# Column layout of the value operands and the attention accumulators in both attention stages: ones columns moved behind the high values, accumulator stride narrowed

A Trainium2 kernel in raw Bass, reviewed for correctness before it was run.

## The reference

~~~python
import numpy as np
import jax
import jax.numpy as jnp
def _softmax(x, axis=-1):
    return jax.nn.softmax(x, axis=axis)
def _gelu(x):
    return jax.nn.gelu(x, approximate=True)
def _silu(x):
    return jax.nn.silu(x)
def _sigmoid(x):
    return jax.nn.sigmoid(x)
def _layernorm(x, axis=-1, eps=1e-05):
    m = jnp.mean(x, axis=axis, keepdims=True)
    v = jnp.var(x, axis=axis, keepdims=True)
    return (x - m) / jnp.sqrt(v + eps)
def _scatter_add(tgt, idx, src, axis=0):
    return tgt.at[idx].add(src)
def _segment_sum(src, seg, n):
    return jax.ops.segment_sum(src, seg, n)
kernel_name = 'mk_hybrid_d1_jaxref_r8_fc5d6f'
def setup_inputs(seed: int=0):
    np.random.seed(seed)
    _w = jnp.asarray
    def _L0_attn_a_setup():
        import jax, jax.numpy as jnp
        import numpy as np
        H, HD, D = (16, 64, 128)
        SCALE = HD ** (-0.5)
        TEMP = 1.0
        EPS = 1e-05
        key = jax.random.key(seed)
        ks = jax.random.split(key, 10)
        B, N = (2, 256)
        lim = 1.0 / np.sqrt(D)
        def lin(k, out_d, in_d):
            k1, k2 = jax.random.split(k)
            W = jax.random.uniform(k1, (out_d, in_d), jnp.float32, -lim, lim)
            b = jax.random.uniform(k2, (out_d,), jnp.float32, -lim, lim)
            return (W, b)
        Wq, bq = lin(ks[0], H * HD, D)
        Wk, bk = lin(ks[1], H * HD, D)
        Wv, bv = lin(ks[2], H * HD, D)
        Wo, bo = lin(ks[3], D, H * HD)
        return {'x': jax.random.normal(ks[4], (B, N, D), jnp.float32), 'adaptive_scale': jnp.ones((H,), jnp.float32), 'Wq': Wq, 'bq': bq, 'Wk': Wk, 'bk': bk, 'Wv': Wv, 'bv': bv, 'Wo': Wo, 'bo': bo, 'gamma': jnp.ones((D,), jnp.float32), 'beta': jnp.zeros((D,), jnp.float32)}
    _L0_attn_a_in = _L0_attn_a_setup()
    def _L0_attn_b_setup():
        import jax, jax.numpy as jnp
        import numpy as np
        INF_APPROX = 1e+30
        ROTARY_BASE = 10000.0
        D_HEAD = 128
        def _rope(x, base=ROTARY_BASE):
            _, length, _, width = x.shape
            half = width // 2
            positions = jnp.arange(length, dtype=x.dtype)
            dims = jnp.arange(half, dtype=x.dtype)
            ang_freqs = jnp.power(base, -dims / half)
            radians = positions[:, None] * ang_freqs[None, :]
            cos = jnp.cos(radians)[None, :, None, :]
            sin = jnp.sin(radians)[None, :, None, :]
            even, odd = jnp.split(x, 2, axis=-1)
            return jnp.concatenate([even * cos - odd * sin, even * sin + odd * cos], axis=-1)
        key = jax.random.key(seed)
        k1, k2, k3, k4, k5 = jax.random.split(key, 5)
        B, T, M, H, D = (2, 512, 128, 8, 128)
        n_layer = 24
        x = jax.random.normal(k1, (B, T, M), dtype=jnp.float32)
        std_qkv = M ** (-0.5)
        std_o = (M * 2 * n_layer) ** (-0.5)
        w_aq = jnp.zeros((M, H, D), dtype=jnp.float32)
        w_ak = std_qkv * jax.random.normal(k3, (M, H, D), dtype=jnp.float32)
        w_av = std_qkv * jax.random.normal(k4, (M, H, D), dtype=jnp.float32)
        w_ao = std_o * jax.random.normal(k5, (H, D, M), dtype=jnp.float32)
        return {'x': x, 'w_aq': w_aq, 'w_ak': w_ak, 'w_av': w_av, 'w_ao': w_ao}
    _L0_attn_b_in = _L0_attn_b_setup()
    def _L0_ffn_setup():
        import jax, jax.numpy as jnp
        import numpy as np
        HIDDEN = 128
        INTER = 512
        key = jax.random.key(seed)
        k1, k2, k3, k4, k5 = jax.random.split(key, 5)
        hidden_states = jax.random.normal(k1, (4, 256, HIDDEN), dtype=jnp.float32)
        W1 = jax.random.normal(k2, (HIDDEN, INTER), dtype=jnp.float32) * (1.0 / np.sqrt(HIDDEN))
        b1 = jax.random.normal(k3, (INTER,), dtype=jnp.float32) * 0.02
        W2 = jax.random.normal(k4, (INTER, HIDDEN), dtype=jnp.float32) * (1.0 / np.sqrt(INTER))
        b2 = jax.random.normal(k5, (HIDDEN,), dtype=jnp.float32) * 0.02
        return {'hidden_states': hidden_states, 'W1': W1, 'b1': b1, 'W2': W2, 'b2': b2}
    _L0_ffn_in = _L0_ffn_setup()
    _d = {'L0_attn_a_x': _L0_attn_a_in['x'], 'L0_attn_a_adaptive_scale': _L0_attn_a_in['adaptive_scale'], 'L0_attn_a_Wq': _L0_attn_a_in['Wq'], 'L0_attn_a_bq': _L0_attn_a_in['bq'], 'L0_attn_a_Wk': _L0_attn_a_in['Wk'], 'L0_attn_a_bk': _L0_attn_a_in['bk'], 'L0_attn_a_Wv': _L0_attn_a_in['Wv'], 'L0_attn_a_bv': _L0_attn_a_in['bv'], 'L0_attn_a_Wo': _L0_attn_a_in['Wo'], 'L0_attn_a_bo': _L0_attn_a_in['bo'], 'L0_attn_a_gamma': _L0_attn_a_in['gamma'], 'L0_attn_a_beta': _L0_attn_a_in['beta'], 'L0_attn_b_w_aq': _L0_attn_b_in['w_aq'], 'L0_attn_b_w_ak': _L0_attn_b_in['w_ak'], 'L0_attn_b_w_av': _L0_attn_b_in['w_av'], 'L0_attn_b_w_ao': _L0_attn_b_in['w_ao'], 'L0_ffn_W1': _L0_ffn_in['W1'], 'L0_ffn_b1': _L0_ffn_in['b1'], 'L0_ffn_W2': _L0_ffn_in['W2'], 'L0_ffn_b2': _L0_ffn_in['b2']}
    _x0 = _d['L0_attn_a_x']
    _d['L0_attn_a_x'] = jax.random.normal(jax.random.fold_in(jax.random.key(seed), 1), (1, 2048, 128), dtype=_x0.dtype)
    del _x0
    return _d
def reference(L0_attn_a_x, L0_attn_a_adaptive_scale, L0_attn_a_Wq, L0_attn_a_bq, L0_attn_a_Wk, L0_attn_a_bk, L0_attn_a_Wv, L0_attn_a_bv, L0_attn_a_Wo, L0_attn_a_bo, L0_attn_a_gamma, L0_attn_a_beta, L0_attn_b_w_aq, L0_attn_b_w_ak, L0_attn_b_w_av, L0_attn_b_w_ao, L0_ffn_W1, L0_ffn_b1, L0_ffn_W2, L0_ffn_b2):
    def _L0_attn_a_ref(x, adaptive_scale, Wq, bq, Wk, bk, Wv, bv, Wo, bo, gamma, beta):
        import jax, jax.numpy as jnp
        import numpy as np
        H, HD, D = (16, 64, 128)
        SCALE = HD ** (-0.5)
        TEMP = 1.0
        EPS = 1e-05
        B, N, _ = x.shape
        Q = (x @ Wq.T + bq).reshape(B, N, H, HD)
        K = (x @ Wk.T + bk).reshape(B, N, H, HD)
        V = (x @ Wv.T + bv).reshape(B, N, H, HD)
        scores = jnp.einsum('bnhd,bmhd->bhnm', Q, K)
        scores = scores * (SCALE * adaptive_scale)[None, :, None, None] / TEMP
        w = jax.nn.softmax(scores, axis=-1)
        attn = jnp.einsum('bhnm,bmhd->bnhd', w, V).reshape(B, N, H * HD)
        y = x + (attn @ Wo.T + bo)
        mu = jnp.mean(y, axis=-1, keepdims=True)
        var = jnp.var(y, axis=-1, keepdims=True)
        return (y - mu) / jnp.sqrt(var + EPS) * gamma + beta
    def _L0_attn_b_ref(x, w_aq, w_ak, w_av, w_ao):
        import jax, jax.numpy as jnp
        import numpy as np
        INF_APPROX = 1e+30
        ROTARY_BASE = 10000.0
        D_HEAD = 128
        def _rope(x, base=ROTARY_BASE):
            _, length, _, width = x.shape
            half = width // 2
            positions = jnp.arange(length, dtype=x.dtype)
            dims = jnp.arange(half, dtype=x.dtype)
            ang_freqs = jnp.power(base, -dims / half)
            radians = positions[:, None] * ang_freqs[None, :]
            cos = jnp.cos(radians)[None, :, None, :]
            sin = jnp.sin(radians)[None, :, None, :]
            even, odd = jnp.split(x, 2, axis=-1)
            return jnp.concatenate([even * cos - odd * sin, even * sin + odd * cos], axis=-1)
        B, T, M = x.shape
        q = jnp.einsum('btm,mhd->bthd', x, w_aq)
        k = jnp.einsum('btm,mhd->bthd', x, w_ak)
        v = jnp.einsum('btm,mhd->bthd', x, w_av)
        q = _rope(q)
        k = _rope(k)
        s = jnp.einsum('bihd,bjhd->bhij', q, k) / D_HEAD
        i = jnp.arange(T)[:, None]
        j = jnp.arange(T)[None, :]
        mask = (i < j).astype(x.dtype)[None, None, :, :]
        s = s - jnp.asarray(INF_APPROX, x.dtype) * mask
        p = jax.nn.softmax(s, axis=-1)
        o = jnp.einsum('bhij,bjhd->bihd', p, v)
        r = jnp.einsum('bihd,hdm->bim', o, w_ao)
        return r
    def _L0_ffn_ref(hidden_states, W1, b1, W2, b2):
        import jax, jax.numpy as jnp
        import numpy as np
        HIDDEN = 128
        INTER = 512
        h = jax.nn.relu(jnp.einsum('bsh,hi->bsi', hidden_states, W1) + b1)
        return jnp.einsum('bsi,ih->bsh', h, W2) + b2
    x = L0_attn_a_x
    x = x + _L0_attn_a_ref(_layernorm(x, axis=-1), L0_attn_a_adaptive_scale, L0_attn_a_Wq, L0_attn_a_bq, L0_attn_a_Wk, L0_attn_a_bk, L0_attn_a_Wv, L0_attn_a_bv, L0_attn_a_Wo, L0_attn_a_bo, L0_attn_a_gamma, L0_attn_a_beta)
    x = x + _L0_ffn_ref(_layernorm(x, axis=-1), L0_ffn_W1, L0_ffn_b1, L0_ffn_W2, L0_ffn_b2)
    x = x + _L0_attn_b_ref(_layernorm(x, axis=-1), L0_attn_b_w_aq, L0_attn_b_w_ak, L0_attn_b_w_av, L0_attn_b_w_ao)
    x = x + _L0_ffn_ref(_layernorm(x, axis=-1), L0_ffn_W1, L0_ffn_b1, L0_ffn_W2, L0_ffn_b2)
    return x
_drawn_inputs = setup_inputs
def setup_inputs(seed=0):
    import zlib
    import numpy as np
    out = dict(_drawn_inputs(seed))
    spreads = {'L0_attn_a_adaptive_scale': (1.0, 0.6),
     'L0_attn_a_gamma': (1.0, 0.2),
     'L0_attn_a_beta': (0.0, 0.1),
     'L0_attn_b_w_aq': (0.0, 0.8)}
    factors = {'L0_attn_a_Wq': 3.882,
     'L0_attn_a_bq': 8.0,
     'L0_attn_a_Wk': 3.829,
     'L0_attn_a_bk': 64.0,
     'L0_attn_a_Wv': 3.165,
     'L0_attn_b_w_ak': 8.0,
     'L0_ffn_b1': 5.075,
     'L0_ffn_b2': 3.446,
     'L0_attn_a_bo': 3.263}
    for name, (base, spread) in spreads.items():
        noise = np.random.default_rng([zlib.crc32(name.encode()), seed]).standard_normal(out[name].shape)
        drawn = base * np.exp(spread * noise) if base else spread * noise
        out[name] = jnp.asarray(drawn.astype(out[name].dtype))
    for name, factor in factors.items():
        out[name] = (out[name] * factor).astype(out[name].dtype)
    return out
~~~

## The kernel before

This version passed the check below.

Parts that the change does not touch are left out, as marked.

~~~python
from contextlib import ExitStack
import numpy as np
import concourse.bass as bass
from concourse import mybir
F32 = mybir.dt.float32
F32R = mybir.dt.float32r
F16 = mybir.dt.float16
I32 = mybir.dt.int32
ALU = mybir.AluOpType
ACT = mybir.ActivationFunctionType
X_AXIS = mybir.AxisListType.X
P = 128
T = 2048
D = 128
TILES = T // P
BLK = 512
BLOCKS = T // BLK
BT = BLK // P
EPS = 1e-5
HA, DA = 16, 64
SCALE_A = DA ** -0.5
ITER_A = HA // 2
UNITS_A = 2 * BLOCKS
STEPS_A = TILES // 2
G_A = UNITS_A * STEPS_A
SLOTS_A = 4
LAG_A = 3
PR_SLOTS = 3
HEAD_STEPS = (0, 4)
MOVES = 6
RINGS_A = 3
WV_AT = 2 * DA
WCOL = WV_AT + DA
V1_AT = 2
V2_AT = V1_AT + DA
VCOL = V2_AT + DA
HB, DB = 8, 128
V1B_AT = 2
V2B_AT = V1B_AT + DB
VB = V2B_AT + DB
ITER_B = HB // 2
UNITS_B = 2 * BLOCKS
MASKED = -65504.0
MASK_UNIT = 2.0 ** 15
LAG_B = 2
SLOTS_B = 4
PR_SLOTS_B = 3
INTER = 512
CH = INTER // P
SETTLE = [("y", 0), ("y", 1), ("y", 2), ("x", 0), ("x", 1), ("y", 3), ("x", 2), ("x", 3)]
SLOTS_LN = 8
LIFT = float(np.log(2.0 ** 8))
ROW_UNIT = 2.0 ** 15
LIFT_B = float(np.log(2.0 ** 4))
OUT_A = 3 * HB
SCALES_B = 3 * HB + 1
def steps_b(qb):
    return BT * (qb + 1)
G_B = 2 * sum(steps_b(q) for q in range(BLOCKS))
def ring_items_a(ul, step, first, last):
    hs, qb = divmod(ul, BLOCKS)
    ahead, at = (1, 2 * step + 4) if step < 6 else (2, 2 * step - 12)
    items = []
    if first and (ul, step) == (3, 3):
        items += [("total",)]
    if not (last and ul + ahead >= UNITS_A):
        items += [("max", ahead, at), ("max", ahead, at + 1)]
    if step == 6 and not (last and ul + 1 == UNITS_A):
        items += [("rows", 1)]
    if ((ul - 1) % UNITS_A) // BLOCKS == 1 and not (first and ul == 0):
# ... lines 71 to 77 left out
PLAN_B = [
# ... lines 79 to 103 left out
SETTLED_STEPS = (7, 9)
ITEMS_OF_PLAN_B = plan_items_b()
# ... lines 106 to 123 left out
RING_A = count_items(ring_items_a, UNITS_A, lambda ul: STEPS_A)
RING_A_LAST = count_items(ring_items_a, UNITS_A, lambda ul: STEPS_A, last=True)
LEAD_A = BLOCKS + 2 + 16 + 1 + 4
ROWS_LEAD = BLOCKS + 16
VALUES_LEAD = (ROWS_LEAD + 1, ROWS_LEAD + 4)
MAX_LEAD = (ROWS_LEAD + 2, ROWS_LEAD + 3, ROWS_LEAD + 5, ROWS_LEAD + 6)
PROJECT_AT = (0, 4, 9, 14)
VALUES_AT = (8, 13, 18, 19)
ROWS_LEAD_B = 5 * BLOCKS + BT
LEAD_B = ROWS_LEAD_B + 1 + 2 * BT + 1
SKIP = 2
END_A = LEAD_A - SKIP + 1 + (ITER_A - 1) * RING_A + RING_A_LAST + 2
# ... lines 136 to 145 left out
ITEMS_A = number_items_a()
# ... lines 147 to 151 left out
PLACES_B = [(it, ul, step) for it in range(ITER_B) for ul in range(UNITS_B) for step in range(steps_b(ul % BLOCKS))]
# ... lines 153 to 164 left out
ITEMS_B, ROWS_OF_B, VALUES_OF_B, END_B = number_items_b()
# ... lines 166 to 176 left out
def build(nc, x, adaptive_scale, Wq, bq, Wk, bk, Wv, bv, Wo, bo, gamma, beta,
          w_aq, w_ak, w_av, w_ao, W1, b1, W2, b2, rope_cos, rope_sin, out):
    ctx = ExitStack()
    with ctx:
        def sb(name, shape, dt=F32):
            return ctx.enter_context(nc.sbuf_tensor(name, shape, dt))
        def pb(name, shape):
            return ctx.enter_context(nc.psum_tensor(name, shape, F32))
        def sem(name):
            return ctx.enter_context(nc.semaphore(name))
        X = sb("X", [P, TILES, D])
        XN = sb("XN", [P, TILES, D])
        XNT = sb("XNT", [P, T])
        VP = sb("VP", [P, 2, TILES, VCOL], F16)
        PAB = sb("PAB", [P, TILES * VB])
        PBUF = sb("PBUF", [P, 3 * 2 * BLK])
        WHB = sb("WHB", [P, HB, 3 * DB], F16)
        WLB = sb("WLB", [P, HB, 3 * DB], F16)
# ... lines 195 to 204 left out
        WOH = sb("WOH", [P, 8, D], F16)
        WOL = sb("WOL", [P, 8, D], F16)
        RAW = sb("RAW", [P, 4 * HA * DA])
        PR = sb("PR", [P, 2, 2 * BLK])
        VF = sb("VF", [P, 2, BLK])
        F = sb("F", [P, 2, BLK])
        HS = sb("HS", [P, BLOCKS, BLK], F16)
        LS = sb("LS", [P, BLOCKS, BLK], F16)
# ... lines 213 to 224 left out
        AT = sb("AT", [P, BLK])
        ATH = sb("ATH", [P, BLK], F16)
        ATL = sb("ATL", [P, BLK], F16)
        AB = sb("AB", [P, BT, DB])
        SHARED = sb("SHARED", [P, max(HA * WCOL + HA + 8 * D + T, 2 * T + HB * D)])
# ... lines 230 to 260 left out
        MROW = sb("MROW", [P, 2, BLK], F16)
# ... lines 262 to 266 left out
        WH, WL = (SHARED[:, i * HA * WCOL // 2:(i + 1) * HA * WCOL // 2].bitcast(F16).rearrange(
            "p (h c) -> p h c", c=WCOL) for i in range(2))
        QKB = SHARED[:, HA * WCOL:HA * WCOL + HA]
# ... lines 270 to 272 left out
        XH, XL = XNT[:, 0:T // 2].bitcast(F16), XNT[:, T // 2:T].bitcast(F16)
        COS = SHARED[:, 0:T]
        SIN = SHARED[:, T:2 * T]
        WAO = SHARED[:, 2 * T:2 * T + HB * D].rearrange("p (h c) -> p h c", c=D)
        WQKB = RAW[:, 0:HB * 2 * DB].rearrange("p (h a c) -> p h a c", a=2, c=DB)
        WVB = RAW[:, HB * 2 * DB:HB * 3 * DB].rearrange("p (h c) -> p h c", c=DB)
        half_ab = SLOTS_A * BLK
        PA = PAB[:, 0:half_ab].bitcast(F16).rearrange("p (s q) -> p s q", s=SLOTS_A)
        PB = PAB[:, half_ab:2 * half_ab].bitcast(F16).rearrange("p (s q) -> p s q", s=SLOTS_A)
        VBS = PAB[:, :].bitcast(F16).rearrange("p (a t c) -> p a t c", a=2, c=VB)
        w_scaled = PAB[:, half_ab:2 * half_ab].rearrange("p (h c) -> p h c", c=P)
        bv_wide = PAB[:, 0:8 * P].rearrange("p (j c) -> p j c", c=P)
        PRA = [PR[:, 0, :], PR[:, 1, :], VF[:, :, :].rearrange("p a q -> p (a q)")]
        PRB = [PR[:, 0, 0:BLK], PR[:, 0, BLK:2 * BLK], PBUF[:, 4 * BLK:5 * BLK]]
        PAH = PBUF[:, 0:2 * BLK].bitcast(F16).rearrange("p (s q) -> p s q", s=SLOTS_B)
        PAL = PBUF[:, 2 * BLK:4 * BLK].bitcast(F16).rearrange("p (s q) -> p s q", s=SLOTS_B)
        SWAP = PR[:, 1, :].rearrange("p (s q) -> p s q", s=2)
        HSF = HS[:, :, :].rearrange("p a q -> p (a q)").bitcast(F32).rearrange("p (s q) -> p s q", s=2)
        F_LEAD = [F[:, 0, :], F[:, 1, :], VF[:, 0, :], VF[:, 1, :]]
        SWAP_LEAD = [SWAP[:, 0, :], SWAP[:, 1, :], HSF[:, 0, :], HSF[:, 1, :]]
        HID = [VP[:, :, :, :].rearrange("p a t c -> p (a t c)")[:, 0:2 * CH * BLK].bitcast(F32),
               PAB[:, 0:CH * BLK]]
        HID = [h.rearrange("p (j q) -> p j q", j=CH) for h in HID]
        mask_raw = F[:, 0, 0:2 * P].rearrange("p (a c) -> p a c", a=2)
        ST = [pb(f"ST{i}", [P, 2 * BLK]) for i in range(2)]
        RING = [pb(f"RING{i}", [P, BLK]) for i in range(2)]
        OO = pb("OO", [P, 2 * BLK])
        O = [OO[:, 0:BLK], OO[:, BLK:2 * BLK]]
        RING3 = [RING[0], RING[1], O[1]]
        QUARTER = [ST[i // 2][:, (i % 2) * BLK:(i % 2 + 1) * BLK] for i in range(4)]
        SB = [QUARTER[0], QUARTER[1]]
        OB = [(O[0], QUARTER[2]), (O[1], QUARTER[2])]
        TURN_B = [O[0], QUARTER[0], QUARTER[1], O[0]]
# ... lines 306 to 449 left out
        def _(pool):
            tick = [0]
            def link(ins):
                tick[0] += 1
                ins.then_inc(pchain, 1)
                pool.wait_ge(pchain, tick[0])
            link(pool.memset(ident[:, :], 0.0))
            pool.affine_select(out=ident[:, :], in_=ident[:, :], compare_op=ALU.not_equal, fill=1.0, base=0,
                               pattern=[[-1, P]], channel_multiplier=1).then_inc(consts, 1)
            link(pool.memset(mask_raw, 0.0))
            pool.affine_select(out=mask_raw[:, 0, :], in_=mask_raw[:, 0, :], compare_op=ALU.is_ge, fill=MASKED,
                               base=0, pattern=[[-1, P]], channel_multiplier=1)
            pool.affine_select(out=mask_raw[:, 1, :], in_=mask_raw[:, 1, :], compare_op=ALU.is_ge, fill=MASKED,
                               base=0, pattern=[[1, P]], channel_multiplier=-1).then_inc(consts, 1)
            link(pool.memset(rowmask[:, :, :], 0.0))
            pool.affine_select(out=rowmask[:, :, :], in_=rowmask[:, :, :], compare_op=ALU.not_equal,
                               fill=1.0 / ROW_UNIT, base=0, pattern=[[-1, BT], [0, P]], channel_multiplier=1).then_inc(consts, 1)
            pool.memset(MROW[:, :, :], 0.0)
            link(pool.memset(row_units[:, :], 0.0))
            pool.memset(row_units[0:BT, :], ROW_UNIT)
            pool.wait_ge(zeros_set, 1)
            for i in range(2):
                ins = pool.memset(KL16[i][0:BT, :], ROW_UNIT)
            ins.then_inc(consts, 1)
            pool.memset(VP[:, :, :, 0:V1_AT], 1.0).then_inc(ones_set, 1)
            for i in range(4):
                pool.wait_ge(wh_ready, i + 1)
                pool.tensor_tensor(WL[:, i * 4:i * 4 + 4, 0:P], w_scaled[:, i * 4:i * 4 + 4, :],
                                   WH[:, i * 4:i * 4 + 4, 0:P], ALU.subtract).then_inc(wl_ready, 1)
            pool.wait_ge(vw_in, 48)
            pool.wait_ge(vscale_ready, 2)
            pool.wait_ge(qk_summed, 2)
            pool.tensor_tensor(bv_wide, bv_col[:, :].unsqueeze(2).broadcast_to((P, 8, P)),
                               vup[:, 0:1].unsqueeze(2).broadcast_to((P, 8, P)), ALU.mult).then_inc(bv_ready, 1)
            def p_low(step, g):
                pool.wait_ge(sa.exps, g + 1)
                wait(pool, sa.pv, g - SLOTS_A + 1)
                s = step % SLOTS_A
                pool.tensor_tensor(PB[:, s, :], PRA[g % PR_SLOTS], PA[:, s, :], ALU.subtract
                                   ).then_inc(p_low_ready, 1)
            pool.wait_ge(bo_ready, 1)
            pool.wait_ge(xnt_put, BLOCKS)
            pool.tensor_tensor(XN[:, :, :], XN[:, :, :], bo_b[:, :].unsqueeze(1).broadcast_to((P, TILES, D)),
                               ALU.add).then_inc(xbo, 1)
            pool.tensor_tensor(X[:, :, :], X[:, :, :], beta_b[:, :].unsqueeze(1).broadcast_to((P, TILES, D)),
                               ALU.add).then_inc(xbo, 1)
            for g in range(ITER_A * G_A):
                u, step = divmod(g, STEPS_A)
                p_low(step, g)
            def scale_weights_b(head):
                pool.wait_ge(b_scaled, 1)
                pool.tensor_tensor(wb_tmp[:, head % 2, 0:2 * DB].rearrange("p (a c) -> p a c", c=DB),
                                   WQKB[:, head, :, :],
                                   b_up[:, 2 * head:2 * head + 2].unsqueeze(2).broadcast_to((P, 2, DB)), ALU.mult)
                at = 2 * HB + head
                pool.tensor_tensor(wb_tmp[:, head % 2, 2 * DB:3 * DB], WVB[:, head, :],
                                   b_up[:, at:at + 1].broadcast_to((P, DB)), ALU.mult).then_inc(wb_put, 1)
            def low_weights_b(head):
                pool.wait_ge(wb_high, head + 1)
# ... lines 509 to 520 left out
            def add_b2(r, b):
                pool.wait_ge(xn_ready, (1 + 2 * r) * BLOCKS + b + 1)
                a = X[:, b * BT:(b + 1) * BT, :]
                pool.tensor_tensor(a, a, b2_b[:, :].unsqueeze(1).broadcast_to((P, BT, D)), ALU.add).then_inc(xb2, 1)
            half = DB // 2
            pool.wait_ge(wb_low, 1)
            for part, src in enumerate((WHB, WLB)):
                two = src[:, 0, 0:2 * DB].rearrange("p (a c) -> p a c", c=DB)
                pool.tensor_copy(swapped_b[:, part, :, 0:half], two[:, :, half:DB])
                pool.tensor_copy(swapped_b[:, part, :, half:DB], two[:, :, 0:half]).then_inc(swapped_ready, 1)
            for b in range(BLOCKS):
                add_b2(0, b)
# ... lines 533 to 535 left out
            def low_b(hs, j, index, f):
                q = slice(j // 2 * BLK, (j // 2 + 1) * BLK)
                high, low = ((QH16, QL16), (KH16, KL16))[j % 2]
                pool.wait_ge(sbb.high_ready, index + 1)
                pool.tensor_tensor(low[hs][:, q], f, high[hs][:, q], ALU.subtract
                                   ).then_inc(sbb.operands_ready, 1)
            for b in range(BLOCKS):
                for i in range(2):
                    j = 2 * b + i
                    rope_sum_b(j, PROJECT_AT[b] + 2 * i + 1, F_LEAD[j % 4], SWAP_LEAD[j % 4])
                for j in (2 * b, 2 * b + 1):
                    low_b(0, j, j, F_LEAD[j % 4])
            pool.wait_ge(x_ready, BLOCKS)
            pool.memset(VBS[:, :, :, 0:V1B_AT], 1.0).then_inc(ones_set, 1)
            for g, (it, ul, step) in enumerate(PLACES_B):
                c0 = max(0, step - BT * (ul % BLOCKS)) * P
                pool.wait_ge(sbb.exps, g + 1)
                wait(pool, sbb.pv, g - SLOTS_B + 1)
                pool.tensor_tensor(PAL[:, g % SLOTS_B, c0:BLK], PRB[g % PR_SLOTS_B][:, c0:BLK],
                                   PAH[:, g % SLOTS_B, c0:BLK], ALU.subtract).then_inc(p_low_ready_b, 1)
                prepared = it * 2 + ul // BLOCKS + 2
                if prepared < HB and (ul % BLOCKS, step) == (2, 7):
                    scale_weights_b(prepared)
                if prepared < HB and (ul % BLOCKS, step) == (3, 0):
                    low_weights_b(prepared)
                for head, n, j in projects_before(g, 1):
# ... lines 562 to 567 left out
        def _(act):
# ... lines 569 to 621 left out
            for i in range(3):
                part = slice(i * 8 * DB, (i + 1) * 8 * DB)
                act.activation(PBUF[:, part], RAW[:, part], ACT.Square, scale=float(np.sqrt(D))).then_inc(b_squared, 1)
            act.wait_ge(wt_act, 2)
            act.activation(wo_squares[:, :], WoT.rearrange("p j c -> p (j c)"), ACT.Square,
# ... lines 627 to 686 left out
            deviations(3 * BLOCKS + 1)
            def high_part_b(hs, j, index, scores_before, f):
                act.wait_ge(sbb.rope_summed, index + 1)
                wait(act, sbb.scores, scores_before)
                q = slice(j // 2 * BLK, (j // 2 + 1) * BLK)
                high = (QH16, KH16)[j % 2]
                act.activation(high[hs][:, q], f, ACT.Copy).then_inc(sbb.high_ready, 1)
            def values_high_b(hs, part, bank, item):
                act.wait_ge(sbb.ring_put, item + 1)
                act.activation(VBS[:, hs, part * BT:(part + 1) * BT, V1B_AT:V2B_AT],
                               bank[:, :].rearrange("p (t c) -> p t c", c=DB), ACT.Copy).then_inc(vb_high, 1)
            def lead_part(j):
                high_part_b(0, j, j, 0, F_LEAD[j % 4])
            def lead_values(part):
                n = VALUES_AT[part]
                values_high_b(0, part, RING3B[n % 3], n)
            high_block(2 * BLOCKS, TURN_B[0])
            normalise(3 * BLOCKS + 1, 1, X, xn_ready)
            deviations(3 * BLOCKS + 2)
# ... lines 706 to 756 left out
        def _(dve):
            tick = [0]
            def link(ins):
                ins.then_inc(chain, 1)
                tick[0] += 1
# ... lines 762 to 769 left out
            def normalise(n, b, src=X, signal=xn_ready):
                slot = n % SLOTS_LN
                dve.wait_ge(std_ready, n + 1)
                dve.reciprocal(rstd[:, slot, :], std[:, slot, :]).then_inc(rstd_ready, 1)
                dve.wait_ge(rstd_ready, n + 1)
                for i in range(BT):
# ... lines 776 to 784 left out
            def scale_and_shift(n):
                slot = n % SLOTS_LN
                dve.wait_ge(std_ready, n + 1)
                dve.reciprocal(rstd[:, slot, :], std[:, slot, :]).then_inc(rstd_ready, 1)
                dve.wait_ge(rstd_ready, n + 1)
                dve.scalar_tensor_tensor(shift[:, slot, :], meanvar[:, slot, :, 0], -1.0, rstd[:, slot, :],
# ... lines 791 to 850 left out
            def low_block(count, b, bank):
                dve.wait_ge(xh_ready, count)
                q = slice(b * BLK, (b + 1) * BLK)
                dve.tensor_tensor(XL[:, q], bank[:, :], XH[:, q], ALU.subtract).then_inc(xnt_ready, 1)
            scale_heads()
            for i in range(4):
# ... lines 857 to 862 left out
            def take_projected_a(head, blk, bank, item):
# ... lines 864 to 866 left out
                    dve.wait_ge(parts_moved[blk], (head * MOVES - 3) * 16)
                bias = QKB[:, head:head + 1]
                link(dve.tensor_scalar(HS[:, blk, :], bank[:, :], bias, None, ALU.add))
                dve.scalar_tensor_tensor(LS[:, blk, :], bank[:, :], bias, HS[:, blk, :],
                                         ALU.add, ALU.subtract).then_inc(sa.ring_taken, 1)
            def take_values_a(hs, half, bank, item):
                dve.wait_ge(sa.ring_put, item + 1)
                vp = VP[:, hs, half * 8:half * 8 + 8, :]
                vf = bank[:, :].rearrange("p (t c) -> p t c", c=DA)
                link(dve.tensor_copy(vp[:, :, V1_AT:V2_AT], vf))
                dve.tensor_tensor(vp[:, :, V2_AT:VCOL], vf, vp[:, :, V1_AT:V2_AT], ALU.subtract
                                  ).then_inc(sa.ring_taken, 1)
            def take_max(s, bank, item, qt, c, width, chunks, last, unit):
                dve.wait_ge(s.ring_put, item + 1)
                dve.reduce_max(maxes[:, qt, c:c + 1], bank[:, 0:width], X_AXIS).then_inc(s.ring_taken, 1)
                if last:
                    dve.wait_ge(s.ring_taken, item + 1)
                    dve.tensor_reduce(negmax[:, :], maxes[:, :, 0:chunks], X_AXIS, ALU.max, negate=True
                                      ).then_inc(s.max_ready, 1)
                    dve.wait_ge(s.max_ready, unit + 1)
# ... lines 887 to 900 left out
            def take_turned(s, bank, item):
                dve.wait_ge(s.ring_put, item + 1)
                link(dve.tensor_copy(ATH[:, :], bank[:, :]))
                dve.tensor_tensor(ATL[:, :], bank[:, :], ATH[:, :], ALU.subtract).then_inc(s.ring_taken, 1)
            def take_turned_b(bank, item, head):
                dve.wait_ge(sbb.ring_put, item + 1)
                at = 2 * HB + head
                dve.tensor_scalar(AT[:, :], bank[:, :], b_down[:, at:at + 1], None, ALU.mult
                                  ).then_inc(sbb.ring_taken, 1)
# ... lines 910 to 916 left out
            def split_wo():
                dve.wait_ge(wo_high, 1)
                dve.scalar_tensor_tensor(WOL[:, :, :], WoT, b_up[:, OUT_A:OUT_A + 1], WOH[:, :, :], ALU.mult,
                                         ALU.subtract).then_inc(wo_low, 1)
            def bound_heads_b(bank, item):
                dve.wait_ge(sa.ring_put, item + 1)
# ... lines 923 to 926 left out
                dve.wait_ge(sa.ring_taken, item + 1)
            def scale_heads_b(part):
                if part == 0:
                    link(dve.tensor_scalar(b_exp[:, :].bitcast(I32), b_bound[:, :].bitcast(I32), 1, 0x7F800000,
                                           ALU.arith_shift_right, ALU.bitwise_and))
                elif part == 1:
                    dve.tensor_scalar(b_up[:, :].bitcast(I32), b_exp[:, :].bitcast(I32), -1.0, float(199 << 23),
                                      ALU.mult, ALU.add)
                elif part == 2:
                    link(dve.tensor_scalar(b_down[:, :].bitcast(I32), b_exp[:, :].bitcast(I32), 1.0,
                                           float(55 << 23), ALU.mult, ALU.add))
                elif part == 3:
                    down = b_down[:, 0:2 * HB].rearrange("p (h a) -> p h a", a=2)
                    dve.scalar_tensor_tensor(exp_scale_b[:, :], down[:, :, 0], 1.0 / DB, down[:, :, 1], ALU.mult,
                                             ALU.mult)
                else:
                    up = b_up[:, 0:2 * HB].rearrange("p (h a) -> p h a", a=2)
                    dve.scalar_tensor_tensor(lifts_b[:, :], up[:, :, 0], LIFT_B * DB, up[:, :, 1], ALU.mult,
                                             ALU.mult).then_inc(b_scaled, 1)
            def take_output_a(bank, item, qb):
# ... lines 947 to 949 left out
                                         ).then_inc(sa.ring_taken, 1)
            def take_output(s, bank, item, acc, qb):
                dve.wait_ge(s.ring_put, item + 1)
                a = acc[:, qb * BT:(qb + 1) * BT, :]
                dve.tensor_tensor(a, a, bank[:, :].rearrange("p (a c) -> p a c", c=D),
                                  ALU.add).then_inc(s.ring_taken, 1)
            def normalise_a(ul, units_done):
                hs, qb = divmod(ul, BLOCKS)
                dve.wait_ge(sa.pv, units_done * STEPS_A)
                o = O[0][:, 0:BT * V2_AT].rearrange("p (q c) -> p q c", c=V2_AT)
                link(dve.reciprocal(rden[:, :], o[:, :, 0]))
                dve.tensor_tensor(A2[:, qb * BT:(qb + 1) * BT, hs * DA:(hs + 1) * DA], o[:, :, V1_AT:V2_AT],
                                  rden[:, :].unsqueeze(2).broadcast_to((P, BT, DA)), ALU.mult
                                  ).then_inc(a2_ready, 1)
            low_block(1, 0, O[0])
            low_block(2, 1, O[1])
            for blk in range(2):
                take_projected_a(0, blk, RING3[blk % 3], blk)
                low_block(3 + blk, 2 + blk, O[blk])
            for blk in range(2, BLOCKS):
                take_projected_a(0, blk, RING3[blk % 3], blk)
            for i in range(2):
                dve.wait_ge(wv_high, i + 1)
                dve.scalar_tensor_tensor(WL[:, i * 8:(i + 1) * 8, WV_AT:WCOL],
                                         QUARTER[i].rearrange("p (a c) -> p a c", c=DA), vup[:, 0:1],
                                         WH[:, i * 8:(i + 1) * 8, WV_AT:WCOL], ALU.mult, ALU.subtract
                                         ).then_inc(wv_ready, 1)
            dve.wait_ge(consts, 4)
            for c in range(BLOCKS):
                for qt in range(BT):
                    n = BLOCKS + c * BT + qt
                    take_max_a(RING3[n % 3], n, qt * BLOCKS + c, 0)
                if c == 1:
                    dve.wait_ge(c_in, 64)
# ... lines 984 to 1026 left out
            def settle(*places):
                for i in places:
# ... lines 1029 to 1033 left out
                    else:
                        dve.wait_ge(sa.ring_taken, END_A if b == 3 else END_A - 2)
                    dve.wait_ge(var_ready, BLOCKS + i)
                    statistics(BLOCKS + i, b, X if what == "x" else XN)
# ... lines 1038 to 1061 left out
            def take_projected_b(j, bank, item, index):
# ... lines 1063 to 1065 left out
                q = slice(j // 2 * BLK, (j // 2 + 1) * BLK)
                half = DB // 2
                dve.tensor_tensor(F[:, s, :], r[:, :], COS[:, q], ALU.mult)
                dve.tensor_tensor(SWAP[0:half, s, :], r[half:P, :], SIN[0:half, q], ALU.mult)
                dve.tensor_tensor(SWAP[half:P, s, :], r[0:half, :], SIN[half:P, q], ALU.mult
                                  ).then_inc(sbb.ring_taken, 1)
            def normalise_b(ul, steps_done):
                dve.wait_ge(sbb.pv, steps_done)
                three, fourth = OB[ul % 2]
                o = three[:, 0:3 * V2B_AT].rearrange("p (a c) -> p a c", c=V2B_AT)
                dve.reciprocal(rden[:, 0:3], o[:, :, 0])
                link(dve.reciprocal(rden[:, 3:4], fourth[:, 0:1]))
                dve.tensor_scalar(AB[:, 3, :], fourth[:, V1B_AT:V2B_AT], rden[:, 3:4], None, ALU.mult
                                  ).then_inc(sbb.fourth_taken, 1)
                dve.tensor_tensor(AB[:, 0:3, :], o[:, :, V1B_AT:V2B_AT],
                                  rden[:, 0:3].unsqueeze(2).broadcast_to((P, 3, DB)), ALU.mult
                                  ).then_inc(sbb.o_taken, 1)
            def take_values_b(hs, part, bank, item, count):
                dve.wait_ge(vb_high, count)
                v = VBS[:, hs, part * BT:(part + 1) * BT, :]
                dve.tensor_tensor(v[:, :, V2B_AT:VB], bank[:, :].rearrange("p (t c) -> p t c", c=DB),
                                  v[:, :, V1B_AT:V2B_AT], ALU.subtract).then_inc(sbb.ring_taken, 1)
            def settle_ffn(b):
                take_ffn(0, b)
                dve.wait_ge(x_ready, b + 1)
                dve.wait_ge(var_ready, 3 * BLOCKS + b)
                statistics(3 * BLOCKS + b, b, X)
                scale_and_shift(3 * BLOCKS + b)
            def take_block_b(b):
                for i in range(2):
                    j, item = 2 * b + i, PROJECT_AT[b] + 2 * i
# ... lines 1097 to 1102 left out
                    dve.tensor_tensor(SWAP_LEAD[j % 4], RING3B[(item + 1) % 3][:, :], SIN[:, q], ALU.mult
                                      ).then_inc(sbb.ring_taken, 1)
            def take_lead_values(part):
                n = VALUES_AT[part]
                take_values_b(0, part, RING3B[n % 3], n, part + 1)
            settle_ffn(0)
            settle_ffn(1)
# ... lines 1110 to 1184 left out
        def _(pe):
# ... lines 1186 to 1284 left out
            for c in range(BLOCKS):
                pe.wait_ge(keys_lead[c], 3 * 16)
                if c == 0:
                    pe.wait_ge(parts_moved[0], 3 * 16)
                for qt in range(BT):
                    max_a(0, qt * BLOCKS + c, BLOCKS + c * BT + qt)
                if c == 1:
                    pe.wait_ge(wt_act, 2)
# ... lines 1293 to 1299 left out
            pe.wait_ge(bo_ready, 1)
            pe.wait_ge(ones_set, 1)
            def pv_a(g, j):
                u, step = divmod(g, STEPS_A)
                if j == 0:
                    pe.wait_ge(p_low_ready, g + 1)
                m = 2 * step + j
                v = VP[:, (u // BLOCKS) % 2, m, :]
                if m == 0:
                    wait(pe, a2_ready, u)
                for qt in range(BT):
                    at = j * BLK + qt * P
                    high, low = PA[:, step % SLOTS_A, at:at + P], PB[:, step % SLOTS_A, at:at + P]
                    o = O[0][:, qt * V2_AT:(qt + 1) * V2_AT]
                    pe.matmul(o, high, v[:, 0:V2_AT], start=(m == 0 and qt == 0), stop=False, skip_group_check=True)
                    pe.matmul(o[:, V1_AT:V2_AT], high, v[:, V2_AT:VCOL], start=False, stop=False,
                              skip_group_check=True)
                    ins = pe.matmul(o, low, v[:, 0:V2_AT], start=False, stop=(m == TILES - 1),
                                    skip_group_check=True)
                if j == 1:
                    ins.then_inc(sa.pv, 1)
            def output_a(item, turned_item, pair):
                claim_a(item)
                pe.wait_ge(sa.ring_taken, turned_item + 1)
                pe.wait_ge(wo_low, 1)
                high, low = WOH[:, pair, :], WOL[:, pair, :]
                for i in range(BT):
                    o, q = RING3[item % 3][:, i * D:(i + 1) * D], slice(i * P, (i + 1) * P)
                    pe.matmul(o, ATH[:, q], high, start=True, stop=False)
                    pe.matmul(o, ATH[:, q], low, start=False, stop=False)
                    ins = pe.matmul(o, ATL[:, q], high, start=False, stop=True)
                ins.then_inc(sa.ring_put, 1)
            def turned_a(item, qb, units_done):
                claim_a(item)
                pe.wait_ge(a2_ready, units_done)
                for i in range(BT):
                    ins = pe.transpose(RING3[item % 3][:, i * P:(i + 1) * P], A2[:, qb * BT + i, :], ident[:, :])
                ins.then_inc(sa.ring_put, 1)
            def scores_a(g):
# ... lines 1339 to 1406 left out
            def hidden(r, b):
                pe.wait_ge(xnt_ready, BLOCKS + b + 1 if r == 0 else 3 * BLOCKS + b - 1)
                for j in range(CH):
                    hidden_part(r, b, j)
# ... lines 1411 to 1433 left out
            def project_b(j, bank, item, head):
# ... lines 1435 to 1440 left out
                pe.matmul(bank[:, :], WHB[:, head, w], XL[:, q], start=False, stop=True).then_inc(sbb.ring_put, 1)
            def values_b(part, bank, item, head):
                claim(sbb, item)
                pe.wait_ge(wb_low, head + 1)
# ... lines 1445 to 1452 left out
            def max_b(hs, qb, i, c, bank, item, head):
# ... lines 1454 to 1460 left out
                pe.matmul(bank[:, 0:width], QH16[hs][:, at:at + P], KH16[hs][:, c * BLK:c * BLK + width],
                          start=(c < qb), stop=True, skip_group_check=True).then_inc(sbb.ring_put, 1)
            def turn_x_b(b):
                pe.wait_ge(xn_ready, 2 * BLOCKS + b + 1)
                turn_block(2 * BLOCKS + b, b, TURN_B[b])
            def project_lead(b):
                pe.wait_ge(xnt_ready, 2 * BLOCKS + b + 1)
                q = slice(b * BLK, (b + 1) * BLK)
                for i in range(2):
# ... lines 1470 to 1475 left out
                    pe.matmul(bank[:, :], low, XH[:, q], start=False, stop=False)
                    pe.matmul(bank[:, :], high, XL[:, q], start=False, stop=True).then_inc(sbb.ring_put, 1)
            def values_lead(part):
                n = VALUES_AT[part]
                values_b(part, RING3B[n % 3], n, 0)
# ... lines 1481 to 1499 left out
            rows(sbb, RING3B[ROWS_LEAD_B % 3], ROWS_LEAD_B, 0)
            pe.wait_ge(ones_set, 2)
            def scores_b(g):
                it, ul, step = PLACES_B[g]
# ... lines 1504 to 1511 left out
                pe.matmul(tile, row_units[:, :], MROW[:, qb % 2, c0:BLK], start=True, stop=False,
                          skip_group_check=True)
                if step >= BT * qb:
                    pe.matmul(SB[g % 2][:, c0:c0 + P], mask_ident[:, :], later_keys_t[:, :], start=False,
                              stop=False, skip_group_check=True)
                pe.matmul(tile, KH16[hs][:, keys], QH16[hs][:, q], start=False, stop=False, skip_group_check=True)
                pe.matmul(tile, KL16[hs][:, keys], QH16[hs][:, q], start=False, stop=False, skip_group_check=True)
                pe.matmul(tile, KH16[hs][:, keys], QL16[hs][:, q], start=False, stop=True, skip_group_check=True
                          ).then_inc(sbb.scores, 1)
            def pv_b(g, half):
                it, ul, step = PLACES_B[g]
                hs, qb = divmod(ul, BLOCKS)
                if half == 0:
                    if step == 0:
                        pe.wait_ge(sbb.ring_taken, VALUES_OF_B[it * 2 + hs] + 1)
                        wait(pe, sbb.o_taken, it * UNITS_B + ul - 1)
                    pe.wait_ge(p_low_ready_b, g + 1)
                v = VBS[:, hs, step, :]
                for qt in range(max(2 * half, step - BT * qb), 2 * half + 2):
                    if step == 0 and qt == 3:
                        wait(pe, sbb.fourth_taken, it * UNITS_B + ul)
                    bank, at = (OB[ul % 2][0], qt * V2B_AT) if qt < 3 else (OB[ul % 2][1], 0)
                    o = bank[:, at:at + V2B_AT]
                    tile = slice(qt * P, (qt + 1) * P)
                    high, low = PAH[:, g % SLOTS_B, tile], PAL[:, g % SLOTS_B, tile]
                    pe.matmul(o, high, v[:, 0:V2B_AT], start=(step == 0 and qt in (0, 3)), stop=False,
                              skip_group_check=True)
                    pe.matmul(o[:, V1B_AT:V2B_AT], high, v[:, V2B_AT:VB], start=False, stop=False,
                              skip_group_check=True)
                    ins = pe.matmul(o, low, v[:, 0:V2B_AT], start=False, stop=(step == BT * qb + qt),
                                    skip_group_check=True)
                if half == 1:
                    ins.then_inc(sbb.pv, 1)
            def settled_b(item, b):
                claim(sbb, item)
                pe.wait_ge(xn_ready, 3 * BLOCKS + b + 1)
                for i in range(BT):
                    ins = pe.transpose(RING3B[item % 3][:, i * P:(i + 1) * P], XN[:, b * BT + i, :], ident[:, :])
                ins.then_inc(sbb.ring_put, 1)
            turned_item_b = None
            def ring_item_b(n, item, it, ul):
                nonlocal turned_item_b
# ... lines 1554 to 1556 left out
                if item[0] == "max":
                    i, c = max_items_b(item[1])[item[2]]
                    other = item[1] < qb
                    max_b(1 - hs if other else hs, item[1], i, c, bank, n, head + other)
                elif item[0] == "rows":
                    rows(sbb, bank, n, it * UNITS_B + target_unit(ul, item[1]))
# ... lines 1563 to 1566 left out
                elif item[0] == "turned":
                    turned(sbb, bank, n, AB, it * UNITS_B + ul)
                    turned_item_b = n
                elif item[0] == "settled":
# ... lines 1571 to 1624 left out
_INS = ['L0_attn_a_x', 'L0_attn_a_adaptive_scale', 'L0_attn_a_Wq', 'L0_attn_a_bq', 'L0_attn_a_Wk', 'L0_attn_a_bk',
# ... lines 1626 to 1628 left out
def kernel(**inputs):
# ... lines 1630 to 1634 left out
    for name, a in [*((n, inputs[n]) for n in _INS), ("rope_cos", cos), ("rope_sin", sin)]:
        a = np.ascontiguousarray(a)
        arrays[f"in_{name}"] = a
        args.append(nc.dram_tensor(f"in_{name}", a.shape, mybir.dt.from_np(a.dtype), kind="ExternalInput").ap())
    args.append(nc.dram_tensor("out_0", (1, T, D), F32, kind="ExternalOutput").ap())
# ... lines 1640 to 1643 left out
~~~

## The change

Each value tile used to start with two fp16 columns of ones, and both were streamed through the PV matmuls, although the softmax denominator needs only one. The change puts the high values at column 0 and the ones after them, so that a PV matmul streams 65 columns instead of 66 in stage A and 129 instead of 130 in stage B. A second ones column stays as padding, so the low values keep their even fp16 start. The accumulator slices and the normalisation follow the new stride, with the denominator read from the last column.

~~~diff
--- before.py
+++ after.py
@@ -30,14 +30,16 @@
 MOVES = 6
 RINGS_A = 3
 WV_AT = 2 * DA
 WCOL = WV_AT + DA
-V1_AT = 2
-V2_AT = V1_AT + DA
+ONE_AT = DA
+O_COLS = ONE_AT + 1
+V2_AT = ONE_AT + 2
 VCOL = V2_AT + DA
 HB, DB = 8, 128
-V1B_AT = 2
-V2B_AT = V1B_AT + DB
+ONEB_AT = DB
+OB_COLS = ONEB_AT + 1
+V2B_AT = ONEB_AT + 2
 VB = V2B_AT + DB
 ITER_B = HB // 2
 UNITS_B = 2 * BLOCKS
 MASKED = -65504.0
@@ -470,9 +472,9 @@
             pool.wait_ge(zeros_set, 1)
             for i in range(2):
                 ins = pool.memset(KL16[i][0:BT, :], ROW_UNIT)
             ins.then_inc(consts, 1)
-            pool.memset(VP[:, :, :, 0:V1_AT], 1.0).then_inc(ones_set, 1)
+            pool.memset(VP[:, :, :, ONE_AT:V2_AT], 1.0).then_inc(ones_set, 1)
             for i in range(4):
                 pool.wait_ge(wh_ready, i + 1)
                 pool.tensor_tensor(WL[:, i * 4:i * 4 + 4, 0:P], w_scaled[:, i * 4:i * 4 + 4, :],
                                    WH[:, i * 4:i * 4 + 4, 0:P], ALU.subtract).then_inc(wl_ready, 1)
@@ -545,9 +547,9 @@
                     rope_sum_b(j, PROJECT_AT[b] + 2 * i + 1, F_LEAD[j % 4], SWAP_LEAD[j % 4])
                 for j in (2 * b, 2 * b + 1):
                     low_b(0, j, j, F_LEAD[j % 4])
             pool.wait_ge(x_ready, BLOCKS)
-            pool.memset(VBS[:, :, :, 0:V1B_AT], 1.0).then_inc(ones_set, 1)
+            pool.memset(VBS[:, :, :, ONEB_AT:V2B_AT], 1.0).then_inc(ones_set, 1)
             for g, (it, ul, step) in enumerate(PLACES_B):
                 c0 = max(0, step - BT * (ul % BLOCKS)) * P
                 pool.wait_ge(sbb.exps, g + 1)
                 wait(pool, sbb.pv, g - SLOTS_B + 1)
@@ -692,9 +694,9 @@
                 high = (QH16, KH16)[j % 2]
                 act.activation(high[hs][:, q], f, ACT.Copy).then_inc(sbb.high_ready, 1)
             def values_high_b(hs, part, bank, item):
                 act.wait_ge(sbb.ring_put, item + 1)
-                act.activation(VBS[:, hs, part * BT:(part + 1) * BT, V1B_AT:V2B_AT],
+                act.activation(VBS[:, hs, part * BT:(part + 1) * BT, 0:ONEB_AT],
                                bank[:, :].rearrange("p (t c) -> p t c", c=DB), ACT.Copy).then_inc(vb_high, 1)
             def lead_part(j):
                 high_part_b(0, j, j, 0, F_LEAD[j % 4])
             def lead_values(part):
@@ -872,10 +874,10 @@
             def take_values_a(hs, half, bank, item):
                 dve.wait_ge(sa.ring_put, item + 1)
                 vp = VP[:, hs, half * 8:half * 8 + 8, :]
                 vf = bank[:, :].rearrange("p (t c) -> p t c", c=DA)
-                link(dve.tensor_copy(vp[:, :, V1_AT:V2_AT], vf))
-                dve.tensor_tensor(vp[:, :, V2_AT:VCOL], vf, vp[:, :, V1_AT:V2_AT], ALU.subtract
+                link(dve.tensor_copy(vp[:, :, 0:ONE_AT], vf))
+                dve.tensor_tensor(vp[:, :, V2_AT:VCOL], vf, vp[:, :, 0:ONE_AT], ALU.subtract
                                   ).then_inc(sa.ring_taken, 1)
             def take_max(s, bank, item, qt, c, width, chunks, last, unit):
                 dve.wait_ge(s.ring_put, item + 1)
                 dve.reduce_max(maxes[:, qt, c:c + 1], bank[:, 0:width], X_AXIS).then_inc(s.ring_taken, 1)
@@ -955,11 +957,11 @@
                                   ALU.add).then_inc(s.ring_taken, 1)
             def normalise_a(ul, units_done):
                 hs, qb = divmod(ul, BLOCKS)
                 dve.wait_ge(sa.pv, units_done * STEPS_A)
-                o = O[0][:, 0:BT * V2_AT].rearrange("p (q c) -> p q c", c=V2_AT)
-                link(dve.reciprocal(rden[:, :], o[:, :, 0]))
-                dve.tensor_tensor(A2[:, qb * BT:(qb + 1) * BT, hs * DA:(hs + 1) * DA], o[:, :, V1_AT:V2_AT],
+                o = O[0][:, 0:BT * O_COLS].rearrange("p (q c) -> p q c", c=O_COLS)
+                link(dve.reciprocal(rden[:, :], o[:, :, ONE_AT]))
+                dve.tensor_tensor(A2[:, qb * BT:(qb + 1) * BT, hs * DA:(hs + 1) * DA], o[:, :, 0:ONE_AT],
                                   rden[:, :].unsqueeze(2).broadcast_to((P, BT, DA)), ALU.mult
                                   ).then_inc(a2_ready, 1)
             low_block(1, 0, O[0])
             low_block(2, 1, O[1])
@@ -1071,21 +1073,21 @@
                                   ).then_inc(sbb.ring_taken, 1)
             def normalise_b(ul, steps_done):
                 dve.wait_ge(sbb.pv, steps_done)
                 three, fourth = OB[ul % 2]
-                o = three[:, 0:3 * V2B_AT].rearrange("p (a c) -> p a c", c=V2B_AT)
-                dve.reciprocal(rden[:, 0:3], o[:, :, 0])
-                link(dve.reciprocal(rden[:, 3:4], fourth[:, 0:1]))
-                dve.tensor_scalar(AB[:, 3, :], fourth[:, V1B_AT:V2B_AT], rden[:, 3:4], None, ALU.mult
+                o = three[:, 0:3 * OB_COLS].rearrange("p (a c) -> p a c", c=OB_COLS)
+                dve.reciprocal(rden[:, 0:3], o[:, :, ONEB_AT])
+                link(dve.reciprocal(rden[:, 3:4], fourth[:, ONEB_AT:OB_COLS]))
+                dve.tensor_scalar(AB[:, 3, :], fourth[:, 0:ONEB_AT], rden[:, 3:4], None, ALU.mult
                                   ).then_inc(sbb.fourth_taken, 1)
-                dve.tensor_tensor(AB[:, 0:3, :], o[:, :, V1B_AT:V2B_AT],
+                dve.tensor_tensor(AB[:, 0:3, :], o[:, :, 0:ONEB_AT],
                                   rden[:, 0:3].unsqueeze(2).broadcast_to((P, 3, DB)), ALU.mult
                                   ).then_inc(sbb.o_taken, 1)
             def take_values_b(hs, part, bank, item, count):
                 dve.wait_ge(vb_high, count)
                 v = VBS[:, hs, part * BT:(part + 1) * BT, :]
                 dve.tensor_tensor(v[:, :, V2B_AT:VB], bank[:, :].rearrange("p (t c) -> p t c", c=DB),
-                                  v[:, :, V1B_AT:V2B_AT], ALU.subtract).then_inc(sbb.ring_taken, 1)
+                                  v[:, :, 0:ONEB_AT], ALU.subtract).then_inc(sbb.ring_taken, 1)
             def settle_ffn(b):
                 take_ffn(0, b)
                 dve.wait_ge(x_ready, b + 1)
                 dve.wait_ge(var_ready, 3 * BLOCKS + b)
@@ -1309,13 +1311,13 @@
                     wait(pe, a2_ready, u)
                 for qt in range(BT):
                     at = j * BLK + qt * P
                     high, low = PA[:, step % SLOTS_A, at:at + P], PB[:, step % SLOTS_A, at:at + P]
-                    o = O[0][:, qt * V2_AT:(qt + 1) * V2_AT]
-                    pe.matmul(o, high, v[:, 0:V2_AT], start=(m == 0 and qt == 0), stop=False, skip_group_check=True)
-                    pe.matmul(o[:, V1_AT:V2_AT], high, v[:, V2_AT:VCOL], start=False, stop=False,
+                    o = O[0][:, qt * O_COLS:(qt + 1) * O_COLS]
+                    pe.matmul(o, high, v[:, 0:O_COLS], start=(m == 0 and qt == 0), stop=False, skip_group_check=True)
+                    pe.matmul(o[:, 0:ONE_AT], high, v[:, V2_AT:VCOL], start=False, stop=False,
                               skip_group_check=True)
-                    ins = pe.matmul(o, low, v[:, 0:V2_AT], start=False, stop=(m == TILES - 1),
+                    ins = pe.matmul(o, low, v[:, 0:O_COLS], start=False, stop=(m == TILES - 1),
                                     skip_group_check=True)
                 if j == 1:
                     ins.then_inc(sa.pv, 1)
             def output_a(item, turned_item, pair):
@@ -1529,17 +1531,17 @@
                 v = VBS[:, hs, step, :]
                 for qt in range(max(2 * half, step - BT * qb), 2 * half + 2):
                     if step == 0 and qt == 3:
                         wait(pe, sbb.fourth_taken, it * UNITS_B + ul)
-                    bank, at = (OB[ul % 2][0], qt * V2B_AT) if qt < 3 else (OB[ul % 2][1], 0)
-                    o = bank[:, at:at + V2B_AT]
+                    bank, at = (OB[ul % 2][0], qt * OB_COLS) if qt < 3 else (OB[ul % 2][1], 0)
+                    o = bank[:, at:at + OB_COLS]
                     tile = slice(qt * P, (qt + 1) * P)
                     high, low = PAH[:, g % SLOTS_B, tile], PAL[:, g % SLOTS_B, tile]
-                    pe.matmul(o, high, v[:, 0:V2B_AT], start=(step == 0 and qt in (0, 3)), stop=False,
+                    pe.matmul(o, high, v[:, 0:OB_COLS], start=(step == 0 and qt in (0, 3)), stop=False,
                               skip_group_check=True)
-                    pe.matmul(o[:, V1B_AT:V2B_AT], high, v[:, V2B_AT:VB], start=False, stop=False,
+                    pe.matmul(o[:, 0:ONEB_AT], high, v[:, V2B_AT:VB], start=False, stop=False,
                               skip_group_check=True)
-                    ins = pe.matmul(o, low, v[:, 0:V2B_AT], start=False, stop=(step == BT * qb + qt),
+                    ins = pe.matmul(o, low, v[:, 0:OB_COLS], start=False, stop=(step == BT * qb + qt),
                                     skip_group_check=True)
                 if half == 1:
                     ins.then_inc(sbb.pv, 1)
             def settled_b(item, b):
~~~

## The check

The check is the build for the chip, then a run in the instruction-level simulator with its race detector on. The run must end, and the outputs must be finite and agree with the reference within bounds. The ways it can end:

A. it passes
B. a data race: two accesses to the same memory (SBUF, PSUM or DRAM) that nothing orders, a PSUM bank conflict among them
C. a semaphore race: a wait that different increments can meet, or an increment or clear that is not ordered with a wait and can change what the wait sees
D. deadlock or hang: instructions wait on each other for ever, whether the build finds the cycle, the simulator stops, or the run times out
E. NaN or inf turns up in an output or on the way
F. wrong values: finite, but they differ from the reference by more than the check allows
G. a read of memory that was never written or still holds another tile's data, or an access out of bounds
H. the build refuses the kernel: no space, an operand or instruction that the hardware rules do not allow, or a check of the builder such as low-precision accumulation
I. the chip stops the program with an error

## The review, before the run

**Constants.** Stage A has `ONE_AT` = 64, `O_COLS` = 65, `V2_AT` = 66 and `VCOL` = 130. Stage B has `ONEB_AT` = 128, `OB_COLS` = 129, `V2B_AT` = 130 and `VB` = 258. `V2_AT`, `VCOL`, `V2B_AT` and `VB` keep their old values. The sizes of `VP` and `PAB`, the `HID` aliases and the low-value columns therefore do not move.

**Value tiles, stage A.** `take_values_a` writes columns 0:64 and 66:130, and the pool memset writes 64:66. These ranges are disjoint and cover the row. PV reads 0:65 and 66:130, so nothing unwritten is read; column 65 is written and never used. `pe.wait_ge(ones_set, 1)` still stands before the first PV. The low part subtracts `vp[:, :, 0:ONE_AT]`, which the linked copy has just written.

**Value tiles, stage B.** ACT writes 0:128, DVE writes 130:258 and pool writes 128:130. DVE still waits on `vb_high` before reading 0:128, and PE waits on `ones_set` 2. The memset remains behind `x_ready` at `BLOCKS`.

The aliased `HID[1]` covers the first 8192 bytes of `PAB`. The last ones pair of head 0 moved from byte 7740 to byte 7996. Both lie inside that range, so the ordering the old layout needed is the one the new layout needs. `HID[0]` covers fp16 columns 0:4096 of `VP`; the last ones pair is now at 4094:4096, and it was inside before as well.

**PSUM slices.** Stage A uses 4·65 = 260 fp32 columns of `O[0]`. Stage B uses 3·129 = 387 columns of `O[0]` or `O[1]`, plus 129 of `QUARTER[2]`. Every slice stays in one 512-column bank. Writer and reader agree: `qt * O_COLS` against `rearrange(..., c=O_COLS)`, and `qt * OB_COLS` against `c=OB_COLS`. Denominators come from `o[:, :, ONE_AT]`, `o[:, :, ONEB_AT]` and `fourth[:, ONEB_AT:OB_COLS]`, with numerators from 0:64 and 0:128. No old offset survives in the shown code.

**Written bits.** The start flag is still given once per bank: `m == 0 and qt == 0` in stage A, `qt in (0, 3)` at step 0 in stage B, where slice 3 has its own bank. The PSUM page of the Trainium skill says such a matmul clears the bits of the whole bank, and that later unflagged matmuls overwrite where the bit is clear and add where it is set. For each slice the first matmul writes all 65 or 129 columns. The low-value matmul then adds to the leading 64 or 128, and the low-probability matmul adds to all. Slices do not overlap, so no column is added onto stale data.

**Odd widths.** This place deserves the least trust. A moving operand of 65 or 129 fp16 columns and slices starting at 65·4 = 260 or 129·4 = 516 bytes are new here. The SBUF page of the Trainium skill requires only element alignment of operand starts, and 260 and 516 are multiples of 4. The output is fp32, so the pairing of narrow PSUM writes does not arise. These PV operands are fp16 and not float32r. The stationary operand is still 128 columns. An unstated even-count rule in the builder is the remaining way to fail.

**Names.** `V1_AT` and `V1B_AT` are gone. Every place that must address the values or the ones is in the diff: two memsets, three value writers, two normalisers and two PV routines. A leftover use in an omitted line would stop the build with a name error. None is suggested by the roles of those lines.

**Semaphores and reuse.** No wait or increment changes. `sa.pv`, `a2_ready`, `sbb.pv`, `o_taken`, `fourth_taken`, `ring_taken` and `vb_high` keep their counts and places. PV and normalisation touch the same banks in the same order, with fewer columns, so no new bank conflict or cycle can arise.

**Numerics.** The same products are summed in the same order. Only a duplicate denominator column is dropped. The reciprocal reads a positive sum, since column 64 or 128 of each value tile is 1.0.

Chances: A 94%, B 1%, C 0.5%, D 0.5%, E 0.5%, F 1%, G 0.5%, H 1.5%, I 0.5%.

Forecast: A.

## The result

The version passed the check. It also gave the right result on a Trainium2 chip.

## Why

**Writer and reader strides.** This is the riskiest place, because the accumulator stride became separate from the operand offset `V2_AT`.

In stage A the writer uses `O[0][:, qt * O_COLS:(qt + 1) * O_COLS]`. The reader uses `O[0][:, 0:BT * O_COLS].rearrange("p (q c) -> p q c", c=O_COLS)`. Slices start at columns 0, 65, 130 and 195, and denominators lie at 64, 129, 194 and 259. A reader left at stride 66 would take slice 1's denominator from column 130, which is the first value column of slice 2. That denominator would be wrong (not run).

Stage B follows the same pattern. Slices start at 0, 129 and 258 in `OB[ul % 2][0]`, and the fourth is alone at column 0 of `QUARTER[2]`. A reader at stride 130 would find slice 1's denominator at 258, again slice 2's first value (not run).

**Operand width.** All matmuls that include the ones stream `v[:, 0:O_COLS]` or `v[:, 0:OB_COLS]`, so just one ones column is read. Had the 66-column operand and output been kept with stride 65, the extra denominator column would have been added into the next slice's first value column (not run). The second ones column is only padding. It keeps `V2_AT` at 66 and `V2B_AT` at 130, so the tile widths 130 and 258 are unchanged.

**Coverage of the value tile.** In stage A, DVE writes 0:64 and 66:130 and the pool engine writes `VP[:, :, :, ONE_AT:V2_AT]`. In stage B, ACT writes 0:128, DVE writes 130:258 and the pool engine writes 128:130. The ranges do not overlap, so the memset needs no ordering against the value writers. PE sees the ones after `pe.wait_ge(ones_set, 1)` and `pe.wait_ge(ones_set, 2)`. A memset left at columns 0:2 would have overlapped the values and left column 64 without its ones (not run).

**Written bits.** The start flag is still `start=(m == 0 and qt == 0)` in stage A and `start=(step == 0 and qt in (0, 3))` in stage B. As the PSUM page of the Trainium skill states, such a matmul clears the bits of the bank in the quadrants it writes. Unflagged matmuls then overwrite clear columns and add to set ones.

At step 0 in stage B, `step - BT * qb` is at most 0, so both halves together visit all four query tiles and every slice gets its first write. The first matmul per slice covers all 65 or 129 columns. The low-value matmul onto the leading 64 or 128 therefore always adds.

**Reuse of the banks.** `wait(pe, a2_ready, u)`, `wait(pe, sbb.o_taken, it * UNITS_B + ul - 1)` and `wait(pe, sbb.fourth_taken, it * UNITS_B + ul)` still hold the next start in the same bank until the normaliser has read it; in stage B the two `O` banks alternate, so the `o_taken` wait looks two units back. No count or increment changed.

**Aliases.** The ones pair moved inside each row. For head 0's last tile in `PAB` it went from byte 7740 to 7996, still under the 8192 bytes of `HID[1]`. The last pair in `VP` lies at fp16 columns 4094:4096, just inside the 4096 of `HID[0]`. The old pair was inside as well, so the region under the earlier ordering is the same.

**Odd widths.** Nothing printed forbids 65 or 129 fp16 moving columns, or fp32 output slices starting at multiples of 260 or 516 bytes. The passing build and the chip run show that these are accepted here.

**Not settled.** No timing is shown, so the gain from one column less is unknown. Whether the padding column is needed is also not shown, since no version without it was run. The orderings around `HID` in the omitted lines are known only through the pass.

## On a chip

The check alone leaves open whether the chip takes the odd-width matmuls as the simulator does; the reported correct result on a Trainium2 chip answers that for this kernel, though how many runs it covers is not shown. The PSUM page of the Trainium skill says that data and written bits persist from earlier kernels on a core, and the code answers this for the PV accumulators with the `start=` flag on the first matmul of each bank's unit.

## The review in hindsight

The forecast was right. The deciding step was the comparison of writer and reader: "`qt * O_COLS` against `rearrange(..., c=O_COLS)`, and `qt * OB_COLS` against `c=OB_COLS`", together with the column counts 260 and 387 inside one 512-column bank. The check that the writers' ranges cover each value row without overlap closed, together with the kept waits, the unwritten-read and race suspicions for the value tiles.

The review named odd widths as the place deserving least trust and closed it as far as the pages allow: element alignment, fp32 output and fp16 operands. It kept a small chance for an unstated builder rule, and the run showed that no such rule stopped this version.

One point could have been sharper. The account of the written bits needs query tiles 0 and 3, whose first matmuls carry the start flag, to be visited at step 0 of a unit. In stage B that follows from `max(2 * half, step - BT * qb)`, which the review did not work out. The conclusion still holds.

## What to carry to other kernels

When an accumulator's stride is separated from the operand layout that used to define it, list every writer and reader of the bank and check that slice start, width and rearranged stride use the same new constant. Check also that no matmul writes more columns than the stride leaves it, since one extra column would land in the neighbouring slice, and that the start flag still comes before every other write of the group in its bank. When constant columns move inside a tile, confirm that all writers together still cover every column that is read and that the ranges are disjoint. Recompute where the moved columns fall in any aliased buffer.
